# Causal masking of the narrow first-pass score blocks: tensor-engine score products, the row maxima on the vector engine, and the helper that selects these units

A Trainium2 kernel in raw Bass, reviewed for correctness before it was run.

## The reference

~~~python
import numpy as np
import jax
import jax.numpy as jnp
def _softmax(x, axis=-1):
    return jax.nn.softmax(x, axis=axis)
def _gelu(x):
    return jax.nn.gelu(x, approximate=True)
def _silu(x):
    return jax.nn.silu(x)
def _sigmoid(x):
    return jax.nn.sigmoid(x)
def _layernorm(x, axis=-1, eps=1e-05):
    m = jnp.mean(x, axis=axis, keepdims=True)
    v = jnp.var(x, axis=axis, keepdims=True)
    return (x - m) / jnp.sqrt(v + eps)
def _scatter_add(tgt, idx, src, axis=0):
    return tgt.at[idx].add(src)
def _segment_sum(src, seg, n):
    return jax.ops.segment_sum(src, seg, n)
kernel_name = 'mk_xattn_ffn_d1_seqx_r4_6f6e0c'
def setup_inputs(seed: int=0):
    np.random.seed(seed)
    _w = jnp.asarray
    def _rec_inputs():
        import jax
        import jax.numpy as jnp
        _rk = jax.random.key(seed)
        x = 7.22e-05 + 1 * jax.random.normal(jax.random.fold_in(_rk, 1), (8, 512, 512), jnp.float32)
        _lenS = 512 - jax.random.randint(jax.random.fold_in(_rk, 7), (8,), 0, max(1, 512 // 4) + 1, jnp.int32)
        _lenS2 = 1601 - jax.random.randint(jax.random.fold_in(_rk, 8), (8,), 0, max(1, 1601 // 4) + 1, jnp.int32)
        _ctx_512P = jax.random.normal(jax.random.fold_in(_rk, 11), (8, 16, 128), jnp.float32)
        _ctx_512c = jax.random.dirichlet(jax.random.fold_in(_rk, 511), 0.3 * jnp.ones((16,), jnp.float32), (8, 1601))
        _ctx_512t = jnp.einsum('bsk,bkd->bsd', _ctx_512c, _ctx_512P)
        _ctx_512t = _ctx_512t * jax.lax.rsqrt(jnp.mean(jnp.square(_ctx_512t)) + 1e-12) * 0.953939
        ctx_512 = -0.000514642 + 1.00011 * (_ctx_512t + 0.3 * jax.random.normal(jax.random.fold_in(_rk, 611), (8, 1601, 128), jnp.float32))
        return (x, ctx_512)
    x, ctx_512 = _rec_inputs()
    def _L0_xattn_setup():
        import jax, jax.numpy as jnp
        import numpy as np
        B, S, H, NH, L = (2, 512, 512, 16, 128)
        HD = H // NH
        key = jax.random.key(seed)
        k1, k2, k3, k4, k5 = jax.random.split(key, 5)
        scale = 0.02
        return {'q': jax.random.normal(k1, (B, S, H), dtype=jnp.float32), 'latent_kv': jax.random.normal(k2, (B, S, L), dtype=jnp.float32), 'Wq': jax.random.normal(k3, (H, H), dtype=jnp.float32) * scale, 'Wkv_expand': jax.random.normal(k4, (2 * H, L), dtype=jnp.float32) * scale, 'Wout': jax.random.normal(k5, (H, H), dtype=jnp.float32) * scale}
    _L0_xattn_all = _L0_xattn_setup()
    _L0_xattn_in = {k: v for k, v in _L0_xattn_all.items() if k in ('Wq', 'Wkv_expand', 'Wout')}
    del _L0_xattn_all
    def _L0_ffn_setup():
        import jax, jax.numpy as jnp
        import numpy as np
        TOP_K = 2
        key = jax.random.key(seed)
        k1, k2, k3, k4, k5 = jax.random.split(key, 5)
        B, S, H, O, E = (2, 256, 512, 512, 8)
        hidden_states = jax.random.normal(k1, (B, S, H), dtype=jnp.float32)
        router_w = jax.random.normal(k2, (O * E, H), dtype=jnp.float32) * 0.02
        router_b = jnp.zeros((O * E,), dtype=jnp.float32)
        expert_w = jax.random.normal(k3, (E, O, H), dtype=jnp.float32) * 0.02
        expert_b = jnp.zeros((E, O), dtype=jnp.float32)
        return {'hidden_states': hidden_states, 'router_w': router_w, 'router_b': router_b, 'expert_w': expert_w, 'expert_b': expert_b}
    _L0_ffn_all = _L0_ffn_setup()
    _L0_ffn_in = {k: v for k, v in _L0_ffn_all.items() if k in ('router_w', 'router_b', 'expert_w', 'expert_b')}
    del _L0_ffn_all
    return {'x': x, 'ctx_512': ctx_512, 'L0_xattn_Wq': _L0_xattn_in['Wq'], 'L0_xattn_Wkv_expand': _L0_xattn_in['Wkv_expand'], 'L0_xattn_Wout': _L0_xattn_in['Wout'], 'L0_ffn_router_w': _L0_ffn_in['router_w'], 'L0_ffn_router_b': _L0_ffn_in['router_b'], 'L0_ffn_expert_w': _L0_ffn_in['expert_w'], 'L0_ffn_expert_b': _L0_ffn_in['expert_b']}
def reference(x, ctx_512, L0_xattn_Wq, L0_xattn_Wkv_expand, L0_xattn_Wout, L0_ffn_router_w, L0_ffn_router_b, L0_ffn_expert_w, L0_ffn_expert_b):
    import jax
    import jax.numpy as jnp
    def _L0_xattn_ref(q, latent_kv, Wq, Wkv_expand, Wout):
        import jax, jax.numpy as jnp
        import numpy as np
        B, S, H, NH, L = (2, 512, 512, 16, 128)
        HD = H // NH
        b, sq, _ = q.shape
        sk = latent_kv.shape[1]
        qp = q @ Wq.T
        kv = latent_kv @ Wkv_expand.T
        k, v = jnp.split(kv, 2, axis=-1)
        qh = qp.reshape(b, sq, NH, HD).transpose(0, 2, 1, 3)
        kh = k.reshape(b, sk, NH, HD).transpose(0, 2, 1, 3)
        vh = v.reshape(b, sk, NH, HD).transpose(0, 2, 1, 3)
        inv_sqrt_d = 1.0 / jnp.sqrt(jnp.float32(HD))
        scores = jnp.einsum('bhqd,bhkd->bhqk', qh, kh) * inv_sqrt_d
        causal = jnp.tril(jnp.ones((sq, sk), dtype=bool))
        scores = jnp.where(causal, scores, jnp.finfo(scores.dtype).min)
        attn = jax.nn.softmax(scores, axis=-1)
        out = jnp.einsum('bhqk,bhkd->bhqd', attn, vh)
        out = out.transpose(0, 2, 1, 3).reshape(b, sq, H)
        return out @ Wout.T
    def _L0_ffn_ref(hidden_states, router_w, router_b, expert_w, expert_b):
        import jax, jax.numpy as jnp
        import numpy as np
        TOP_K = 2
        B, S, H = hidden_states.shape
        E, O, _ = expert_w.shape
        T = B * S
        h = hidden_states.reshape(T, H)
        logits = (h @ router_w.T + router_b).reshape(T, O, E)
        probs = jax.nn.softmax(logits.astype(jnp.float32), axis=-1)
        w, sel = jax.lax.top_k(probs, TOP_K)
        w = w / jnp.sum(w, axis=-1, keepdims=True)
        w = w.astype(h.dtype)
        t_idx = jnp.arange(T)[:, None, None]
        c = jnp.zeros((T, E), dtype=h.dtype).at[t_idx, sel].add(w)
        expert_out = jnp.einsum('th,eoh->teo', h, expert_w) + expert_b[None, :, :]
        final = jnp.einsum('te,teo->to', c, expert_out)
        return final.reshape(B, S, O)
    x = x + _L0_xattn_ref(_layernorm(x, axis=-1), ctx_512, L0_xattn_Wq, L0_xattn_Wkv_expand, L0_xattn_Wout)
    x = x + _L0_ffn_ref(_layernorm(x, axis=-1), L0_ffn_router_w, L0_ffn_router_b, L0_ffn_expert_w, L0_ffn_expert_b)
    return x
_drawn_inputs = setup_inputs
def setup_inputs(seed=0):
    import zlib
    import numpy as np
    out = dict(_drawn_inputs(seed))
    spreads = {'L0_ffn_router_b': (0.0, 0.1), 'L0_ffn_expert_b': (0.0, 0.1)}
    factors = {'L0_xattn_Wq': 22.881}
    for name, (base, spread) in spreads.items():
        noise = np.random.default_rng([zlib.crc32(name.encode()), seed]).standard_normal(out[name].shape)
        drawn = base * np.exp(spread * noise) if base else spread * noise
        out[name] = jnp.asarray(drawn.astype(out[name].dtype))
    for name, factor in factors.items():
        out[name] = (out[name] * factor).astype(out[name].dtype)
    return out
~~~

## The kernel before

This version passed the check below.

Parts that the change does not touch are left out, as marked.

~~~python
from contextlib import ExitStack
import concourse.bass as bass
from concourse import mybir
ALU = mybir.AluOpType
ACT = mybir.ActivationFunctionType
F32 = mybir.dt.float32
F32R = mybir.dt.float32r
BF16 = mybir.dt.bfloat16
AX_X = mybir.AxisListType.X
P = 128
B, S, H = 8, 512, 512
NH, HD = 16, 32
KC = H // P
QB = S // P
HC = P // HD
NE, O = 8, 512
ND = NE - 1
NT = B * S // P
NB = B * KC
UNITS = QB * 2
LEAD = 3
AHEAD = 3
STACK = 3 * HD
SHIFT_ROWS = 2
STACK_DMAS = 3 * HC // 2
SCALE = float(HD) ** -0.5
EPS = 1e-5
MASKED = -1e30
def build(nc, x, ctxT, wqT, wkvT, woT, routerT, router_b, expertT, expert_b, out):
    ctx = ExitStack()
    with ctx:
        def sem(name):
            return ctx.enter_context(nc.semaphore(name))
# ... lines 34 to 76 left out
        QH, QL, KH, KL = range(4)
# ... lines 78 to 119 left out
        EARLY = 3
# ... lines 121 to 151 left out
        x1 = nc.dram_tensor("x1", [NT * P, H], F32, kind="Internal").ap()
        lg_all = nc.dram_tensor("lg_all", [NT * P, ND * O], F32, kind="Internal").ap()
        w_fix = nc.dram_tensor("w_fix", [NE, H, O], F32, kind="Internal").ap()
        rows_neg = nc.dram_tensor("rows_neg", [NE, KC * O], F32, kind="Internal").ap()
        rows_less = nc.dram_tensor("rows_less", [ND, O], F32, kind="Internal").ap()
        rows_bias = nc.dram_tensor("rows_bias", [ND, O], F32, kind="Internal").ap()
        hT_all = nc.dram_tensor("hT_all", [NT * P, 2 * H], F32, kind="Internal").ap()
        pairs = [ctx.enter_context(nc.psum_tensor(f"pair{i}", [P, 2, 512], F32)) for i in range(2)]
        ps = [ctx.enter_context(nc.psum_tensor(f"ps{i}", [P, 512], F32)) for i in range(4, 8)]
# ... lines 161 to 176 left out
        names = """
            const_z const_one const_mask const_r wk_in wv_in wq0_in wq_in wo_in wk_hi wq0_hi wq1_hi wq_hi wv_hi wo_hi wk_lo wq0_lo wq1_lo wq_lo wv_lo wo_lo x0_in x1_in x2_in x_in ctx_in ln_st ln_var ln_rs ln_nm ln_nb xn_ok xT_mm xT_hi xT_lo ctx_split q_mm q_hi q_lo
            k_mm k_hi k_lo first0 first1 second0 second1 third0 third1 stacked0 stacked1 st_ones v_mm v_ok scores negmax turned nm_hi nm_lo rows_in shifted exps causal added pv summed
            logs recips refined o_ok o_hi o_lo wo_mm x1_ok xr_in0 xr_in1 xs_in0 xs_in1 x1_out0 x1_out1
            fw_hi fw_lo prep_in prep_ok prep_out base_in late_in fw_fix fixed fix_erows one_ok xb_in0 xb_in1 ln2_st ln2_var ln2_rs ln2_nm ln2_nb hn_ok
# ... lines 182 to 188 left out
        def some(value):
            return not isinstance(value, int) or value > 0
        COUNTS = NE
        SUMS = NE - 1
        FIRSTS = (NE - 1) * 3
        FIRST_GROUPS = ((1, 2), (3, 4), (5, 6), (7,))
        STEPS = 5
        PIECES = 6
        PER_ROUTE = 4
        PER_EXPERT = 3
        FIRST = 3
        FIRST_ORDER = [(0, 0), (0, 1), (1, 0), (1, 1), (0, 2), (1, 2)]
        FIRST_ORDER += [(k, i) for k in range(2, ND) for i in range(FIRST)]
        FIRST_POST = 4
        ROUTED = (NT - 1 - FIRST_POST) * PER_ROUTE
        FINISHING = NT * PIECES + PIECES
# ... lines 205 to 208 left out
        def route_pieces(t):
            if t < FIRST_POST or t == NT - 1:
                return []
            return [divmod(w, PIECES) for w in range((t - FIRST_POST) * PER_ROUTE, (t - FIRST_POST + 1) * PER_ROUTE)]
        def expert_pieces(t):
            if t == 0:
                return []
            first = ROUTED + (t - 1) * PER_EXPERT
            return [divmod(w, PIECES) for w in range(first, min(first + PER_EXPERT, FINISHING))]
        def last_sum(i):
            return xr[:, i, :] if i < 2 else o_sb[i - 1][:]
        def f32(ap):
            return ap.bitcast(F32)
        def three(pe, dst, lh, ll, rh, rl, start, stop):
            pe.matmul(dst, lh, rh, start=start, stop=False)
            pe.matmul(dst, lh, rl, start=False, stop=False)
            return pe.matmul(dst, ll, rh, start=False, stop=stop)
        def target(c, v):
            k = v + LEAD
            return 1 + k // UNITS, k % UNITS
        def masked(c, v, last):
            return v in (3, 4)
        def out_bank(i, last):
            return i % 2 if last else 0
        def block_of(v):
            return QB - 1 - v // 2
        def both_heads(bank, w):
            return bank[:, 0:2 * w].rearrange("p (j w) -> p j w", j=2)
        def first_pass_of(v):
            return both_heads(s_ps[:, v % 2], P) if v >= UNITS - 2 else s_ps
        def second_pass_of(v):
            return both_heads(e_ps[:, v % 2], S - v // 2 * P) if v >= UNITS // 2 else e_ps
        TURN = 5
        LAST = 7
        QUERY = {0: 0, 2: 1, 3: 2, 4: 3}
        VALUE = {0: 0, 2: 1, 3: 2, 5: 3}
        SUMMED = 1
        STATISTICS = ((2, 0), (2, 1), (3, 0), (3, 1))
        NORMALISED = ((2, 7), (3, 1), (3, 3), (3, 7))
        WARMING = (16, 2, 3, 3)
        LAST_GROUP = {3: 0, 5: 1, 7: 2}
        TURNED = {1: 0, 4: 1, 5: 2, 6: 3}
        TURNED_HI = {1: 0, 4: 1, 5: 2, 6: 3}
        TURNED_LO = {1: 0, 4: 1, 6: 2, 7: 3}
        TURNED_PS = (j_ps[0], d_ps, o_ps, j_ps[0])
        OUT_BUF = (0, 1, 2, 0)
# ... lines 255 to 262 left out
        SPLIT = {(3, 5): 0, (3, 6): 1, (0, 1): -2, (0, 7): -1}
        SPLIT_LAST = {(3, 0): 0, (3, 2): 1, (0, 1): -2, (0, 6): -1}
        ADDS = 2 * (QB - 1)
# ... lines 266 to 269 left out
        OUT_STEPS = (((1, 0), (1, 1), (1, 2), (1, 3)), ((1, 5), (1, 6), (1, 7), (2, 0)),
                     ((2, 2), (2, 3), (2, 4), (2, 5)), ((3, 0), (3, 2), (3, 3), (3, 5)))
        RESIDUALS = ((1, 4), (2, 1), (2, 7), (3, 7))
        OUT_FIRST_LAST = ((1, 0), (1, 4), (2, 0), (2, 4))
        def key_rest(c):
            return {0: (0, 7), 1: (1, 7), 2: (2, 7), 3: (3, 7)}[c]
        FIX_EXPERT = 1
        EXPERT_FIXES = 2 * NE
        FIXED = ((2, 0), (2, 1), (3, 0), (3, 1), (3, 2), (3, 3))
        FIXES = 5
        FIX_EARLY = {(3, 0): tuple((0, q) for q in range(FIXES)),
                     (3, 4): tuple((1, q) for q in range(FIXES - 1))}
        def out_block(c, v, last):
            if not last:
                for i, steps in enumerate(OUT_STEPS):
# ... lines 285 to 291 left out
            return None
        def summed_block(c, v, last):
            if not last:
                return RESIDUALS.index((c, v)) if (c, v) in RESIDUALS else None
# ... lines 296 to 298 left out
        SLOTS = {"ln": QB, "ln2": 2}
        NORMED = {"ln": "xn_ok", "ln2": "hn_ok"}
# ... lines 301 to 307 left out
        PREPARED = 16 * (2 + KC)
        RAW_BASE = routerT[:, 0, :].rearrange("(c p) o -> p c o", p=P)
# ... lines 310 to 315 left out
        FIRST_STACKS = ("first", "second", "third")
        STACK_SP = ((0, 1), (0, 2), (0, 0), (2, 1), (2, 2), (2, 0))
        STACK_ACT = ((1, 2), (1, 0), (1, 1), (3, 2), (3, 0), (3, 1))
        FIRST_STEPS = (0, 2, 4, 6, 1, 3, 5, 7)
        STACK_SECOND = ((0, 0), (1, 1), (0, 2), (1, 0), (0, 1), (1, 2), (2, 0), (3, 1), (2, 2), (3, 0), (2, 1), (3, 2))
# ... lines 321 to 330 left out
        FIRST_X = ("x0_in", "x1_in", "x2_in", "x_in")
        KEYS, VALUES = slice(0, H), slice(H, 2 * H)
        CHUNK0, CHUNK1, CHUNKS = slice(0, P), slice(P, 2 * P), slice(2 * P, H)
        WQ_ROWS = wqT.rearrange("(c p) n -> p c n", p=P)
        block = ctx.enter_context(nc.Block())
        @block.sync
        def _(sp):
# ... lines 338 to 408 left out
            def load_corrections(c):
                sp.wait_ge(s["shifted"], (NB - KC + c) * UNITS)
                rows, base, ks, done = ((rows_e, base_e, slice(0, EARLY), s["base_in"]) if c == 2 else
                                        (rows_l, base_l, slice(EARLY, ND), s["late_in"]))
# ... lines 413 to 421 left out
            def epilogue():
                sp.wait_ge(s["shifted"], NB * UNITS)
                load_block(0, 0)
                load_block(1, 1)
# ... lines 426 to 525 left out
            with sp.Fori(0, NT // 2 - 1) as pair:
                t = pair * 2
                expert_pair(t, True)
            expert_pair(NT - 2, False)
            sp.wait_ge(s["y_out"], NT * 16)
        @block.tensor
        def _(pe):
# ... lines 533 to 556 left out
            def keys(c, b, bank):
                if c == 0:
                    pe.wait_ge(s["ctx_split"], (b + 1) * 2)
                cols = slice(c * P, (c + 1) * P)
                three(pe, bank[:], wkv_h[:, cols], wkv_l[:, cols], ctx_h[:], ctx_l[:], True, True)\
                    .then_inc(s["k_mm"], 1)
            def values(kb, bank=j_ps[0]):
                rows = slice(kb * P, (kb + 1) * P)
                three(pe, bank[:], ctx_h[:, rows], ctx_l[:, rows], wkv_h[:, H:2 * H], wkv_l[:, H:2 * H],
                      True, True)\
                    .then_inc(s["v_mm"], 1)
            def project_out(b, i, c, bank):
                rows = slice(i * P, (i + 1) * P)
                mm = three(pe, j_ps[bank][:], oT_h[:, c, rows], oT_l[:, c, rows], wo_h[:, c, :], wo_l[:, c, :],
                           c == 0, c == KC - 1)
                if c == KC - 1:
                    mm.then_inc(s["wo_mm"], 1)
            def scores(n, c, v, heads=(0, 1), mask=False):
                u = n * UNITS + v
                i, pair = block_of(v), v % 2
                w = (i + 1) * P
                if v < 2 and 0 in heads:
                    wait_stacked(pe, n, pair)
                dst = first_pass_of(v)
                narrow = v >= UNITS - 2
                for j in heads:
                    hh = 2 * pair + j
                    if narrow:
                        pe.wait_ge(s["negmax"], 2 * u - 1 if pair == 0 else 2 * u - 2)
                    elif v == 0:
                        pe.wait_ge(s["negmax"], 2 * u - 2 + 2 * j)
                    else:
                        pe.wait_ge(s["negmax"], 2 * u - 1 + j)
                    mm = pe.matmul(dst[:, j, 0:w], qk_st[c][0:STACK, 0, hh, i * P:w], qk_st[c][0:STACK, 1, hh, 0:w],
                                   start=(j == 0 or not narrow), stop=not mask, skip_group_check=narrow)
                    if not mask:
                        mm.then_inc(s["scores"], 1)
                if narrow:
                    pe.matmul(dst, ident_r[:], mask_r[:].rearrange("p q -> p () q").broadcast_to([P, 2, P]), start=False,
                              stop=True, skip_group_check=True).then_inc(s["scores"], 2)
                elif mask:
                    for j in heads:
                        pe.matmul(dst[:, j, i * P:w], ident_r[:], mask_r[:], start=False, stop=True)\
                            .then_inc(s["scores"], 1)
            def turn_maxima(n, c):
                pe.wait_ge(s["negmax"], (n + 1) * UNITS * 2)
                if some(n - 1):
                    pe.wait_ge(s["refined"], 2 * (n - 1))
                pe.transpose(r_ps, nmax[:, c % 2, :], ident[:]).then_inc(s["turned"], 1)
            def shifted_scores(n, c, v, final=False):
                u = n * UNITS + v
                dst = (s_ps if v % 2 else e_ps) if final else second_pass_of(v)
                shared = not final and v >= UNITS // 2
                kb, pair = v // 2, v % 2
                w = S - kb * P
                if v == 0:
                    pe.wait_ge(s["rows_in"], (n + 1) * (16 * SHIFT_ROWS))
                if final and v:
                    if v >= 2:
                        pe.wait_ge(s["exps"], u - 1)
                elif v > UNITS // 2:
                    pe.wait_ge(s["exps"], u - 1)
                elif some(u):
                    pe.wait_ge(s["exps"], u)
                for j in range(2):
                    hh = 2 * pair + j
                    mm = pe.matmul(dst[:, j, 0:w], qk_st[c][0:STACK + SHIFT_ROWS, 1, hh, kb * P:(kb + 1) * P],
                                   qk_st[c][0:STACK + SHIFT_ROWS, 0, hh, kb * P:S], start=(j == 0 or not shared),
                                   stop=not final, skip_group_check=shared)
                if final:
                    for j in range(2):
                        mm = pe.matmul(dst[:, j, 0:P], mask_r[:], ident_r[:], start=False, stop=True)
                mm.then_inc(s["shifted"], 1)
            def values_of(n, c, b, kb):
                pe.wait_ge(s["causal"], n * UNITS + 2 * kb + 2)
                pe.wait_ge(s["v_ok"], b * QB + kb + 1)
                if kb == 0:
                    if some(n):
                        pe.wait_ge(s["o_ok"], n)
                for hh in range(HC):
                    h = c * HC + hh
                    mm = pe.matmul(o_ps[hh * HD:(hh + 1) * HD, kb * P:S], v_sb[:, kb, h * HD:(h + 1) * HD],
                                   pT[kb][:, hh, :], start=(kb == 0), stop=(kb == QB - 1),
                                   tile_position=(0, hh * HD), skip_group_check=True)
                if kb > 0:
                    mm.then_inc(s["pv"], 1)
            def first_sums(n, turned):
# ... lines 644 to 646 left out
                for hh in range(HC):
                    mm = pe.matmul(d_ps[hh * HD:(hh + 1) * HD, 0:P], ones[:], pT[0][:, hh, 0:P],
                                   start=True, stop=True, tile_position=(0, hh * HD), skip_group_check=True)
                mm.then_inc(s["pv"], 1)
            def other_sums(n):
# ... lines 652 to 656 left out
            def last_group(kb):
                n, c, b = NB - 1, KC - 1, B - 1
                pe.wait_ge(s["exps"], n * UNITS + 2 * kb + 2)
                if kb == 0:
                    pe.wait_ge(s["x1_ok"], b * QB)
# ... lines 662 to 676 left out
            def first_scores(v):
# ... lines 678 to 683 left out
                if pair:
                    pe.wait_ge(s["negmax"], v + 1)
                elif v >= 4:
                    pe.wait_ge(s["v_ok"], v // 2 + 1)
# ... lines 688 to 691 left out
                if narrow:
                    pe.matmul(dst[:, :, i * P:w], ident_r[:], mask_r[:].rearrange("p q -> p () q").broadcast_to([P, 2, P]),
                              start=False, stop=True, skip_group_check=True).then_inc(s["scores"], 2)
                else:
                    for j in range(2):
                        pe.matmul(dst[:, j, i * P:w], ident_r[:], mask_r[:], start=False, stop=True,
                                  skip_group_check=True).then_inc(s["scores"], 1)
            def warm(times, bank):
                for _ in range(times):
# ... lines 701 to 747 left out
            for v in FIRST_STEPS[2:]:
                first_scores(v)
            pe.wait_ge(s["negmax"], 2 * UNITS - 2)
            warm(4, o_ps[:, 0:P])
            turn_maxima(0, 0)
            for v in range(LEAD):
                scores(1, 1, v, (0, 1) if v < LEAD - 1 else (0,))
                if v < LEAD - 1:
                    warm((6, 3)[v], o_ps[:, 0:P])
            pe.wait_ge(s["st_ones"], KC)
            def body(b, first, more, further):
                last = not more
                held = [("K", b * KC + AHEAD - 1), ("Q" if first else "K", b * KC + AHEAD - 1)]
                def take(bank, task, k):
                    freed(*held[bank])
                    held[bank] = (task, k)
                for c in range(KC):
                    n = b * KC + c
                    ahead = more or c == 0
                    def project(v):
                        i, chunk = out_block(c, v, last)
                        if i == 0:
                            pe.wait_ge(s["o_hi"], (b - 1) * KC + chunk + 1)
                            pe.wait_ge(s["o_lo"], (b - 1) * KC + chunk + 1)
                        if chunk == 0:
                            take(out_bank(i, last), "WO", (b - 1) * QB + i)
                        project_out(b - 1, i, chunk, out_bank(i, last))
                    def turn_block_of(k):
                        g = (b + 1) * QB + k
                        if k in (0, KC - 1):
                            take(0, "LNT", g)
                        elif k == 1:
                            pe.wait_ge(s["nm_hi"], n + 1)
                            pe.wait_ge(s["nm_lo"], n + 1)
                            if not first:
                                pe.wait_ge(s["refined"], 2 * n)
                        elif not first:
                            pe.wait_ge(s["o_ok"], n)
                        turn_features(g, k)
                    def turned_done(k):
                        freed("LNT", (b + 1) * QB + k)
                    if first and c == 1:
                        pe.wait_ge(s["wo_hi"], 2)
                        pe.wait_ge(s["wo_lo"], 1)
                    for v in range(UNITS):
                        out = not first and out_block(c, v, last) is not None
                        final = last and c == KC - 1
                        shifted_scores(n, c, v, final)
                        g, vv = target(c, v - 1)
                        if not masked((c if v else c - 1) % KC, (v - 1) % UNITS, last) and (more or c + g < KC):
                            scores(n + g, (c + g) % KC, vv, (1,))
                        if v in QUERY and ahead:
                            if QUERY[v] == 0:
                                take(1, "Q", n + AHEAD)
                            queries(n + AHEAD, (c + AHEAD) % KC, QUERY[v])
                        if c == 0 and more and v in TURNED:
                            turn_block_of(TURNED[v])
                        if c == 0 and v in VALUE and not first:
                            take(0, "V", b * QB + VALUE[v])
                            values(VALUE[v])
                        if v == SUMMED and not (first and c == 0):
                            finish_group(n - 1, (c - 1) % KC, b if c else b - 1)
                        if final and v in LAST_GROUP:
                            last_group(LAST_GROUP[v])
                        if v == key_step(c) and ahead:
                            take(key_bank(c), "K", n + AHEAD)
                            keys((c + AHEAD) % KC, b if c == 0 else b + 1, j_ps[key_bank(c)])
                        if v == LAST and not final:
                            if c == 0 and more:
                                turned_done(2)
                            values_of(n, c, b, 0)
                            first_sums(n, more or c < KC - 1)
                            values_of(n, c, b, 1)
                        if out:
                            project(v)
                        g, vv = target(c, v)
                        if more or c + g < KC:
                            if masked(c, v, last):
                                scores(n + g, (c + g) % KC, vv, mask=True)
                            else:
                                scores(n + g, (c + g) % KC, vv, (0,))
                        if v == TURN and (more or c < KC - 1):
                            if c == 0 and more:
                                turned_done(1)
                            turn_maxima(n + 1, c + 1)
            def epilogue():
                last_group(QB - 1)
                pe.wait_ge(s["exps"], NB * UNITS)
                for i in range(QB):
                    for c in range(KC - 1):
                        project_last(i, c)
                turn_block(0, 0)
                for i in range(QB):
                    project_last(i, KC - 1)
# ... lines 842 to 861 left out
            def first_three():
                for n, (k, i) in enumerate(FIRST_ORDER):
# ... lines 864 to 869 left out
                    if n < 2:
                        pe.wait_ge(s["refined"], 2 * (NB - 1 + n))
                    elif n < 2 + QB:
                        pe.wait_ge(s["x1_ok"], (B - 1) * QB + n - 1)
                    else:
# ... lines 875 to 928 left out
        def _(act):
# ... lines 930 to 935 left out
            def hi_router(k):
# ... lines 937 to 940 left out
                act.activation(w_h[:, k], w_raw[:, k], ACT.Copy).then_inc(s["fw_hi"], 1)
            def hi_weight(dst, src, loaded, done):
                act.wait_ge(s[loaded], 16)
                act.activation(dst, src, ACT.Copy).then_inc(s[done], 1)
            def turned_tokens(g, i, bank):
                act.wait_ge(s["xT_mm"], g + 1)
# ... lines 947 to 995 left out
            act.dma_start(own_row[0:ND, :], routerT[0, 1:NE, :]).then_inc(s["prep_in"], 16)
            act.dma_start(neg_row[0:ND, :], routerT[0, 0:1, :].broadcast_to([ND, O])).then_inc(s["prep_in"], 16)
            act.dma_start(bias_row[0:ND, :], router_b[1:NE, :]).then_inc(s["prep_in"], 16)
            act.dma_start(bias_base[0:ND, :], router_b[0:1, :].broadcast_to([ND, O])).then_inc(s["prep_in"], 16)
            act.dma_start(neg_expert[0:NE, :], expertT[0, :, :]).then_inc(s["prep_in"], 16)
            def stack(n, parts):
# ... lines 1002 to 1043 left out
            def body(b, first, more, further):
                last = not more
                for c in range(KC):
                    n = b * KC + c
                    ahead = more or c == 0
                    for v in range(UNITS):
# ... lines 1050 to 1055 left out
                        if some(n):
                            act.wait_ge(s["pv"], (n - 1) * QB + kb + 1)
                            act.wait_ge(s["added"], (n - 1) * ADDS + max(v - 1, v % 2 + 1))
                        act.activation(pT[kb][:, pair:pair + 2, :], src[:, :, 0:S - kb * P], ACT.Exp, bias=zero[:])\
                            .then_inc(s["exps"], 1)
# ... lines 1061 to 1162 left out
            def copy_logits(t, k):
# ... lines 1164 to 1170 left out
                else:
# ... lines 1172 to 1181 left out
                    dst = (ev_a[:, 0, :], ev_a[:, 1, :], ev_a[:, 2, :], ev_d[:, 0, :], ev_d[:, 1, :], ev_c[:],
                           ev_a[:, 0, :])[k]
                act.activation(dst, l_ps[k % 4], ACT.Copy).then_inc(s["lg_ok"], 1)
                if t == NT - 1 and k == 2:
                    act.wait_ge(s["lg_ok"], t * ND + 3)
# ... lines 1187 to 1192 left out
            HI_LATE = {3: 2, 6: 3, 9: 4, 12: 5, 15: 6}
# ... lines 1194 to 1266 left out
        def _(dve):
            def statistics(g, slot, src, name):
                dve.bn_stats(stats[:, slot, :], src).then_inc(s[name + "_st"], 1)
            def mean_variance(g, slot, name):
# ... lines 1271 to 1274 left out
                dve.bn_aggr(moments[:, slot, :], stats[:, slot, :]).then_inc(s[name + "_var"], 1)
            def normed(g, slot, src, dst, name, ok):
                dve.wait_ge(s[name + "_rs"], (g + 1) * 2)
                dve.tensor_scalar(dst, src, moments[:, slot, 0:1], rstd[:, slot:slot + 1], ALU.subtract, ALU.mult)\
                    .then_inc(s[ok], 1)
            def block_statistics(b, i):
                if b == 0:
                    dve.wait_ge(s[FIRST_X[i]], 16)
                elif i == 0:
                    dve.wait_ge(s["x_in"], (b + 1) * 16)
                statistics(b * QB + i, i, xt[:, i, :], "ln")
# ... lines 1286 to 1290 left out
                cols = slice(i * P, (i + 1) * P)
                dve.tensor_tensor(xnT_l[:, :, cols], bank[:].rearrange("p (k q) -> p k q", k=KC),
                                  f32(xnT_h[:, :, cols]), ALU.subtract).then_inc(s["xT_lo"], 1)
            def lo_features(g, k):
                dve.wait_ge(s["xT_hi"], g + 1)
                dve.tensor_tensor(xnT_l[:, k, :], TURNED_PS[k][:], f32(xnT_h[:, k, :]), ALU.subtract).then_inc(s["xT_lo"], 1)
            def lo_of(n, part, name, bank):
                dve.wait_ge(s[name + "_hi"], n + 1)
                full, heads = bank, heads_of(n)
                hi = f32(heads[:, part - 1])
                if name == "q":
                    dve.scalar_tensor_tensor(heads[:, part], full[:], SCALE, hi, ALU.mult, ALU.subtract)\
                        .then_inc(s["q_lo"], 1)
                else:
                    dve.tensor_tensor(heads[:, part], full[:], hi, ALU.subtract).then_inc(s["k_lo"], 1)
            def maxima(n, c, v, mask=False):
                u = n * UNITS + v
                i, pair = block_of(v), v % 2
                if v == 0 and some(n - 1):
                    dve.wait_ge(s["turned"], n - 1)
                if mask:
                    at = 2 * pair * QB + i
                    dve.wait_ge(s["scores"], 2 * u + 2)
                    dve.tensor_reduce(nmax[:, c % 2, at:at + QB + 1:QB], first_pass_of(v)[:, :, 0:(i + 1) * P], AX_X, ALU.max,
                                      negate=True).then_inc(s["negmax"], 2)
                for j in range(0 if mask else 2):
                    at = (2 * pair + j) * QB + i
                    dve.wait_ge(s["scores"], 2 * u + 1 + j)
                    row = s_ps[:, j, 0:(i + 1) * P]
                    dve.tensor_tensor_reduce(row, row, future[:, S - (i + 1) * P:S], -1.0, -MASKED, ALU.add, ALU.min,
                                             accum_out=nmax[:, c % 2, at:at + 1]).then_inc(s["negmax"], 1)
            def lo_shift(n):
                dve.wait_ge(s["nm_hi"], n + 1)
                if some(n * (16 * SHIFT_ROWS)):
                    dve.wait_ge(s["rows_in"], n * (16 * SHIFT_ROWS))
                rows = slice(0, HC * QB)
                dve.tensor_tensor(nm_l[rows, :], r_ps, f32(nm_h[rows, :]), ALU.subtract).then_inc(s["nm_lo"], 1)
            def refined(n, c, totals=d_ps):
                dve.wait_ge(s["recips"], n + 1)
                o = o_sb[OUT_BUF[c]]
                dve.scalar_tensor_tensor(totals[:], totals[:], -1.0, o[:], ALU.mult, ALU.mult).then_inc(s["refined"], 1)
                dve.wait_ge(s["refined"], 2 * n + 1)
                dve.scalar_tensor_tensor(o[:], totals[:], 2.0, o[:], ALU.add, ALU.mult).then_inc(s["refined"], 1)
            def scaled(n, c, totals=o_ps):
# ... lines 1335 to 1367 left out
            def first_maxima(k, v):
                i, pair = block_of(v), v % 2
                at = 2 * pair * QB + i
                dve.wait_ge(s["scores"], 2 * k + 2)
                dve.tensor_reduce(nmax[:, 0, at:at + QB + 1:QB], first_banks(v)[:, :, 0:(i + 1) * P], AX_X,
                                  ALU.max, negate=True).then_inc(s["negmax"], 2)
            for k, v in enumerate(FIRST_STEPS):
                first_maxima(k, v)
# ... lines 1376 to 1379 left out
            for v in range(LEAD):
                maxima(1, 1, v)
            def body(b, first, more, further):
                last = not more
                for c in range(KC):
                    n = b * KC + c
                    ahead = more or c == 0
                    for v in range(UNITS):
                        if v == TURN + 1 and (more or c < KC - 1):
                            lo_shift(n + 1)
                        if not (first and c == 0):
                            if v == refined_step(c, first):
                                refined(n - 1, (c - 1) % KC)
                            if v == scaled_step(c, first):
                                scaled(n - 1, (c - 1) % KC)
                        i = None if first else summed_block(c, v, last)
                        if i is not None:
                            residual(b - 1, i, out_bank(i, last))
                        if (c, v) == key_rest(c) and more:
                            lo_of(n + AHEAD, KL, "k", j_ps[key_bank(c)])
                        if c == 0 and more and v in TURNED_LO:
                            lo_features((b + 1) * QB + TURNED_LO[v], TURNED_LO[v])
                        if (c, v) in STATISTICS and further:
                            block_statistics(b + 2, STATISTICS.index((c, v)))
                        g, vv = target(c, v)
                        if more or c + g < KC:
                            maxima(n + g, (c + g) % KC, vv, masked(c, v, last))
                        if (c, v) == key_rest(c) and last and c == 0:
                            lo_of(n + AHEAD, KL, "k", j_ps[key_bank(c)])
                        if QUERY.get(v) == KC - 1 and ahead:
                            lo_of(n + AHEAD, QL, "q", j_ps[1])
                        if last:
                            for k, q in FIX_EARLY.get((c, v), ()):
                                fix_router(k, q)
            def epilogue():
                refined(NB - 1, KC - 1, last_d_ps)
                scaled(NB - 1, KC - 1, last_o_ps)
                stats2(0, 0)
                mean_variance(0, 0, "ln2")
                stats2(1, 1)
                mean_variance(1, 1, "ln2")
                norm2(0, 0)
# ... lines 1422 to 1433 left out
            def fix_router(k, q):
# ... lines 1435 to 1444 left out
                if q < 2:
                    dve.tensor_tensor(w, w, base[:, half], ALU.subtract).then_inc(s["fw_fix"], 1)
                elif q < 4:
                    dve.wait_ge(s["fw_fix"], k * FIXES + q - 1)
                    row = rows[:, j, 1:2, :].broadcast_to([P, KC // 2, O])
                    dve.tensor_tensor(w, w, row, ALU.add).then_inc(s["fw_fix"], 1)
                else:
                    dve.wait_ge(s["fw_fix"], k * FIXES + 3)
# ... lines 1453 to 1486 left out
            def best_two(t, piece):
# ... lines 1488 to 1497 left out
                elif piece == 1:
                    dve.wait_ge(s["top"], at + 1)
                    dve.tensor_tensor(tree[:, 0:2], tree[:, 2:4], tree[:, 4:6], ALU.max)
                    dve.tensor_tensor(tree[:, 2:4], tree[:, 2:4], tree[:, 4:6], ALU.min).then_inc(s["top"], 1)
                    dve.tensor_tensor(tree[:, 6:8], tree[:, 6:8], tree[:, 8:10], ALU.max).then_inc(s["top"], 1)
                else:
                    dve.wait_ge(s["top"], at + 3)
                    dve.tensor_tensor(tree[:, 4], tree[:, 0], tree[:, 1], ALU.min)
                    dve.tensor_tensor(tree[:, 6:8], tree[:, 6:8], tree[:, 2:4], ALU.max).then_inc(s["top"], 1)
                    dve.wait_ge(s["top"], at + 4)
                    dve.tensor_tensor(tree[:, 8:10], tree[:, 0:7:6], tree[:, 1:8:6], ALU.max).then_inc(s["top"], 1)
                    if t:
                        dve.wait_ge(s["u_ok"], t * ND)
                    dve.wait_ge(s["top"], at + 5)
                    dve.tensor_tensor(second[:], tree[:, 4], tree[:, 9], ALU.max).then_inc(s["second_ok"], 1)
                    dve.wait_ge(s["second_ok"], t + 1)
                    dve.tensor_tensor(gap, tree[:, 8], second[:], ALU.subtract).then_inc(s["gap_ok"], 1)
# ... lines 1515 to 1557 left out
            WEIGHED = {3: (0, 1, 2), 4: (3, 4, 5), 5: (6, 7)}
# ... lines 1559 to 1611 left out
        def _(pool):
# ... lines 1613 to 1627 left out
            pool.wait_ge(s["const_mask"], 1)
            pool.tensor_tensor(ident_r[:], ident[:], zero[:].broadcast_to([P, P]), ALU.add).then_inc(s["const_r"], 1)
            pool.tensor_tensor(mask_r[:], diagonal, zero[:].broadcast_to([P, P]), ALU.add).then_inc(s["const_r"], 1)
            def lo_context(b):
                pool.wait_ge(s["ctx_split"], b * 2 + 1)
                pool.tensor_tensor(ctx_l[:], ctx_raw[:], f32(ctx_h[:]), ALU.subtract).then_inc(s["ctx_split"], 1)
            def split_context(b):
                pool.wait_ge(s["ctx_in"], (b + 1) * 16)
                if some(b * KC):
                    pool.wait_ge(s["k_mm"], b * KC)
                    pool.wait_ge(s["v_mm"], b * QB)
                pool.tensor_tensor(ctx_h[:], ctx_raw[:], zero[:].broadcast_to([P, S]), ALU.add).then_inc(s["ctx_split"], 1)
                lo_context(b)
            def lo_outputs(n, c):
# ... lines 1642 to 1654 left out
            def offset(t, i, name, out):
# ... lines 1656 to 1659 left out
                pool.tensor_tensor(out[:, i:i + 1], out[:, i:i + 1], minus_one[:], ALU.mult)\
                    .then_inc(s[name + "_nb"], 1)
            def lo_weight(made, dst, src, hi, done):
                pool.wait_ge(s[made], 1)
                pool.tensor_tensor(dst, src, f32(hi), ALU.subtract).then_inc(s[done], 1)
            for i in range(QB):
                deviation(i, i, "ln")
# ... lines 1667 to 1731 left out
            def body(b, first, more, further):
                for c in range(KC):
                    n = b * KC + c
                    for v in range(UNITS):
                        if n < NB - 1:
                            hide_future(n * UNITS + v, v // 2, v)
                        if v >= 2 and n < NB - 1:
                            pool.wait_ge(s["causal"], n * UNITS + v + 1)
                            add(n, v)
                        if v == 0 and c == 1 and more:
# ... lines 1742 to 1779 left out
_OUT = "out_0_dram"
def kernel(x, ctx_512, L0_xattn_Wq, L0_xattn_Wkv_expand, L0_xattn_Wout, L0_ffn_router_w, L0_ffn_router_b,
# ... lines 1782 to 1798 left out
    args = [nc.dram_tensor(n, a.shape, mybir.dt.from_np(a.dtype), kind="ExternalInput").ap()
            for n, a in arrays.items()]
    out = nc.dram_tensor(_OUT, (B * S, H), F32, kind="ExternalOutput").ap()
# ... lines 1802 to 1805 left out
~~~

## The change

The first pass of attention computes score blocks only to find each row's maximum. For the last two units of a group, where both heads share one PSUM bank, the causal mask used to be added by an extra tensor-engine matmul and both heads were reduced in one vector instruction. The change drops those mask matmuls and lets `tensor_tensor_reduce` add `future` while it takes the maximum, as the wider units already do. The helper `masked(c, v, last)` gives way to `narrow(v)`, which is asked about the target unit directly.

~~~diff
--- before.py
+++ after.py
@@ -225,10 +225,10 @@
             return pe.matmul(dst, ll, rh, start=False, stop=stop)
         def target(c, v):
             k = v + LEAD
             return 1 + k // UNITS, k % UNITS
-        def masked(c, v, last):
-            return v in (3, 4)
+        def narrow(v):
+            return v >= UNITS - 2
         def out_bank(i, last):
             return i % 2 if last else 0
         def block_of(v):
             return QB - 1 - v // 2
@@ -570,35 +570,30 @@
                 mm = three(pe, j_ps[bank][:], oT_h[:, c, rows], oT_l[:, c, rows], wo_h[:, c, :], wo_l[:, c, :],
                            c == 0, c == KC - 1)
                 if c == KC - 1:
                     mm.then_inc(s["wo_mm"], 1)
-            def scores(n, c, v, heads=(0, 1), mask=False):
+            def scores(n, c, v, heads=(0, 1)):
                 u = n * UNITS + v
                 i, pair = block_of(v), v % 2
                 w = (i + 1) * P
                 if v < 2 and 0 in heads:
                     wait_stacked(pe, n, pair)
                 dst = first_pass_of(v)
-                narrow = v >= UNITS - 2
+                shared = narrow(v)
                 for j in heads:
                     hh = 2 * pair + j
-                    if narrow:
+                    if shared:
                         pe.wait_ge(s["negmax"], 2 * u - 1 if pair == 0 else 2 * u - 2)
                     elif v == 0:
                         pe.wait_ge(s["negmax"], 2 * u - 2 + 2 * j)
                     else:
                         pe.wait_ge(s["negmax"], 2 * u - 1 + j)
                     mm = pe.matmul(dst[:, j, 0:w], qk_st[c][0:STACK, 0, hh, i * P:w], qk_st[c][0:STACK, 1, hh, 0:w],
-                                   start=(j == 0 or not narrow), stop=not mask, skip_group_check=narrow)
-                    if not mask:
+                                   start=(j == 0 or not shared), stop=True, skip_group_check=shared)
+                    if not shared:
                         mm.then_inc(s["scores"], 1)
-                if narrow:
-                    pe.matmul(dst, ident_r[:], mask_r[:].rearrange("p q -> p () q").broadcast_to([P, 2, P]), start=False,
-                              stop=True, skip_group_check=True).then_inc(s["scores"], 2)
-                elif mask:
-                    for j in heads:
-                        pe.matmul(dst[:, j, i * P:w], ident_r[:], mask_r[:], start=False, stop=True)\
-                            .then_inc(s["scores"], 1)
+                if shared:
+                    mm.then_inc(s["scores"], 2)
             def turn_maxima(n, c):
                 pe.wait_ge(s["negmax"], (n + 1) * UNITS * 2)
                 if some(n - 1):
                     pe.wait_ge(s["refined"], 2 * (n - 1))
@@ -793,9 +788,9 @@
                         out = not first and out_block(c, v, last) is not None
                         final = last and c == KC - 1
                         shifted_scores(n, c, v, final)
                         g, vv = target(c, v - 1)
-                        if not masked((c if v else c - 1) % KC, (v - 1) % UNITS, last) and (more or c + g < KC):
+                        if not narrow(vv) and (more or c + g < KC):
                             scores(n + g, (c + g) % KC, vv, (1,))
                         if v in QUERY and ahead:
                             if QUERY[v] == 0:
                                 take(1, "Q", n + AHEAD)
@@ -821,10 +816,10 @@
                         if out:
                             project(v)
                         g, vv = target(c, v)
                         if more or c + g < KC:
-                            if masked(c, v, last):
-                                scores(n + g, (c + g) % KC, vv, mask=True)
+                            if narrow(vv):
+                                scores(n + g, (c + g) % KC, vv)
                             else:
                                 scores(n + g, (c + g) % KC, vv, (0,))
                         if v == TURN and (more or c < KC - 1):
                             if c == 0 and more:
@@ -1302,22 +1297,17 @@
                     dve.scalar_tensor_tensor(heads[:, part], full[:], SCALE, hi, ALU.mult, ALU.subtract)\
                         .then_inc(s["q_lo"], 1)
                 else:
                     dve.tensor_tensor(heads[:, part], full[:], hi, ALU.subtract).then_inc(s["k_lo"], 1)
-            def maxima(n, c, v, mask=False):
+            def maxima(n, c, v):
                 u = n * UNITS + v
                 i, pair = block_of(v), v % 2
                 if v == 0 and some(n - 1):
                     dve.wait_ge(s["turned"], n - 1)
-                if mask:
-                    at = 2 * pair * QB + i
-                    dve.wait_ge(s["scores"], 2 * u + 2)
-                    dve.tensor_reduce(nmax[:, c % 2, at:at + QB + 1:QB], first_pass_of(v)[:, :, 0:(i + 1) * P], AX_X, ALU.max,
-                                      negate=True).then_inc(s["negmax"], 2)
-                for j in range(0 if mask else 2):
+                for j in range(2):
                     at = (2 * pair + j) * QB + i
-                    dve.wait_ge(s["scores"], 2 * u + 1 + j)
-                    row = s_ps[:, j, 0:(i + 1) * P]
+                    dve.wait_ge(s["scores"], 2 * u + (2 if narrow(v) else 1 + j))
+                    row = first_pass_of(v)[:, j, 0:(i + 1) * P]
                     dve.tensor_tensor_reduce(row, row, future[:, S - (i + 1) * P:S], -1.0, -MASKED, ALU.add, ALU.min,
                                              accum_out=nmax[:, c % 2, at:at + 1]).then_inc(s["negmax"], 1)
             def lo_shift(n):
                 dve.wait_ge(s["nm_hi"], n + 1)
@@ -1402,9 +1392,9 @@
                         if (c, v) in STATISTICS and further:
                             block_statistics(b + 2, STATISTICS.index((c, v)))
                         g, vv = target(c, v)
                         if more or c + g < KC:
-                            maxima(n + g, (c + g) % KC, vv, masked(c, v, last))
+                            maxima(n + g, (c + g) % KC, vv)
                         if (c, v) == key_rest(c) and last and c == 0:
                             lo_of(n + AHEAD, KL, "k", j_ps[key_bank(c)])
                         if QUERY.get(v) == KC - 1 and ahead:
                             lo_of(n + AHEAD, QL, "q", j_ps[1])
~~~

## The check

The check is the build for the chip, then a run in the instruction-level simulator with its race detector on. The run must end, and the outputs must be finite and agree with the reference within bounds. The ways it can end:

A. it passes
B. a data race: two accesses to the same memory (SBUF, PSUM or DRAM) that nothing orders, a PSUM bank conflict among them
C. a semaphore race: a wait that different increments can meet, or an increment or clear that is not ordered with a wait and can change what the wait sees
D. deadlock or hang: instructions wait on each other for ever, whether the build finds the cycle, the simulator stops, or the run times out
E. NaN or inf turns up in an output or on the way
F. wrong values: finite, but they differ from the reference by more than the check allows
G. a read of memory that was never written or still holds another tile's data, or an access out of bounds
H. the build refuses the kernel: no space, an operand or instruction that the hardware rules do not allow, or a check of the builder such as low-precision accumulation
I. the chip stops the program with an error

## The review, before the run

**Unit selection.** With `LEAD = 3` and `UNITS = 8`, `target(c, 3)` gives `vv = 6` and `target(c, 4)` gives `vv = 7`. So `narrow(vv)` holds exactly where `v in (3, 4)` held. For the delayed second head, `target(c, v - 1)` is narrow at v = 4 and 5, as before. At v = 0, `target(c, -1)` gives unit 2, which is not narrow, as before. Every narrow call uses the default `heads=(0, 1)`, so `mm` is head 1's matmul when `mm.then_inc(s["scores"], 2)` runs.

**`scores` counts.** Wide units add 1 per head and narrow units add 2 on the last matmul, so every unit adds 2. The vector engine waits for `2 * u + 2` before either narrow head. It therefore never reads head 0 while head 1 is still being written to the same bank. Waiting for `1 + j` here would also have been met only by the +2.

**`negmax` counts.** One increment of 2 became two increments of 1, so the intermediate odd value needs checking.
- Unit 6 waits for `2 * u - 1`, which is unit 5 head 0, the last user of bank 0.
- Unit 7 waits for `2 * u - 2`, which is the end of unit 5, the last user of bank 1.
- The next group's unit 0 waits for `2u - 2` on head 0, which is both heads of unit 6. It waits for `2u` on head 1, which is both heads of unit 7.
- `turn_maxima` waits for `(n + 1) * 16`.

No wait is satisfied by a half-finished narrow unit. All increments come from one engine in order.

**PSUM writes, new on the narrow units.** The reduce now writes `row` back in place, where the old `tensor_reduce` only read. Head 0 owns columns 0:128 and head 1 owns 128:256 of `s_ps[:, v % 2]`, so the two instructions are disjoint. Their `accum_out` columns differ by `QB`. The next tensor-engine write to each bank is behind the waits above. While the vector engine handles unit 6 in bank 0, the tensor engine may write unit 7 in bank 1, which is another bank. In the last group, `shifted_scores` with `final` reuses `s_ps` only after `turn_maxima` has waited for all 16 maxima on the same queue.

**Accumulate flags.** Head 0 has `start=True`, which clears the written-bits of the whole bank. Head 1 has `start=False` on clear bits, so it overwrites. The Trainium skill's PSUM page gives this as a valid way for two groups with disjoint columns to share a bank. `shifted_scores` already does the same on `e_ps` with `skip_group_check`. Both matmuls now have `stop=True`, so no group stays open.

**Shapes and mask.** For i = 0 the mask slice is `future[:, 384:512]`. Unit i = 3 reads `future[:, 0:512]` and needs its last 128 columns to be the diagonal block, so the slice is written and has the right content. `first_pass_of(v)[:, j, 0:128]` is a [128, 128] view, and for wide units the expression is the old `s_ps[:, j, ...]`.

**Numerics.** Masked entries become about +1e30 after the factor -1.0 and lose the minimum. Key 0 is never masked, so every row has a finite result. The stored value is still the negated maximum. The second pass and `hide_future` do not change.

**Deadlock.** The tensor engine loses instructions and no wait changes on either engine. Program order between units is the same.

**Least trust.** The name `narrow` is now a function in the enclosing scope, while `first_scores` uses `if narrow:`. The old enclosing scope shows no such name, so `first_scores` must assign its own local in the lines left out, and that local shadows the function. A use of `masked` in the parts left out would stop the build, but every visible use was converted.

Chances: A 92%, B 2%, C 1%, D 1%, E 0.5%, F 1.5%, G 0.5%, H 1%, I 0.5%.

Forecast: A.

## The result

The version passed the check. It also gave the right result on a Trainium2 chip.

## Why

The run passed in the simulator with its race detector on, and a Trainium2 chip gave the right result. The printed code shows why at the risky places that are printed.

**Which units are narrow.** With `LEAD = 3` and `UNITS = 8`, `target(c, 3)` and `target(c, 4)` give units 6 and 7. So `narrow(vv)` is true exactly where `v in (3, 4)` was true. Asking `narrow(v)` instead would have split units 6 and 7 into two calls. Each call would have run `mm.then_inc(s["scores"], 2)`, adding 4 per unit instead of 2.

**Reading a finished bank.** Both heads of a narrow unit share one bank, `both_heads(s_ps[:, v % 2], P)`. The only increment is the 2 on head 1's matmul, the later of the two. The vector engine waits for `2 * u + 2` before either head, so it does not touch the bank while head 1 is being written. One increment per head, with the wide wait `1 + j`, would have let the vector engine work on head 0 during head 1's matmul in the same bank.

**Writing the bank again.** The new reduce writes `row` in place as well as reading it, so a later matmul into a narrow unit's bank must follow both of that unit's reduces. `negmax` stands at `2 * u + 2` only after both.
- Unit 6 waits for `2 * u - 1`, which is unit 5's head 0, the last user of bank 0.
- Unit 7 waits for `2 * u - 2`, which covers all of unit 5.
- The next group's unit 0 waits for `2 * u - 2 + 2 * j`. That is all of unit 6 for bank 0 and all of unit 7 for bank 1.

None of these stops at the odd value that splitting the +2 created. Leaving `.then_inc(s["negmax"], 2)` on each of the two reduces would have run the count ahead and released these matmuls early.

**The row that is reduced.** `row = first_pass_of(v)[:, j, 0:(i + 1) * P]` replaced `row = s_ps[:, j, 0:(i + 1) * P]`. For wide units they are the same. For unit 6 head 1 the old text would have named bank 1, which the tensor engine may be filling with unit 7, since unit 7 waits only for unit 5.

**Accumulation.** Head 0 has `start=True` and head 1 has `start=False` on other columns of the bank. The Trainium skill's PSUM page states that the first clears the written-bits of the whole bank, and that a later group on disjoint columns then overwrites. If head 1 had also started, its clear would have been harmless for finished head 0 data, because nothing accumulates there any more.

**Mask and maximum.** For block 0 the slice is `future[:, 384:512]`, the last 128 columns of the mask that the wide units already use. Unmasked columns decide the minimum of the negated scores, as before.

What is not settled: the filling of `future` and the start of `first_scores`, where `if narrow:` needs a local of that name, are left out above. No variant with one of the slips is shown; each is not run. No timing is shown, so whether the change is faster is unknown.

## On a chip

A simulator pass leaves open whether the two engines really stay off one bank at chip timing; the Trainium skill's PSUM page says a collision there raises an error and can corrupt data even without one. Here the chip gave the right result, and the `scores` and `negmax` waits in the code do not depend on timing. How many chip runs there were is not shown.

## The review in hindsight

The review forecast a pass and was right. The deciding step was the `negmax` list: it took one new thing, an odd count in the middle of a narrow unit, and compared it with the waits of units 6 and 7, of the next group's unit 0 and of `turn_maxima`, and concluded "No wait is satisfied by a half-finished narrow unit."

The second deciding step was noticing that the reduce now writes the bank that `tensor_reduce` only read, and following that write to unit 7, to the next group's unit 0 and to the `final` use of `s_ps`.

It left two doubts, both about lines left out: the local `narrow` in `first_scores`, and a stray use of `masked`. The pass agrees with its reading of both. One omission: it noted that the new row expression equals the old one for wide units, but did not say that the old expression would have put unit 6 head 1 in the wrong bank.

## What to carry to other kernels

When one semaphore increment of 2 is split into two of 1, list every wait on that semaphore and check that none that relies on both halves can be met by the value in between. When a reduce that only read PSUM becomes one that writes back in place, check again what orders the next matmul into that bank. Where two heads share a bank on the same partitions and the second head's matmul does not wait for the first head's reader, the reader must wait for the last matmul into the bank, and the row it names must follow the shared layout.
